# Tensor-engine issue order around the second layer-norm's row centring and the layer-2 block matmuls

A Trainium2 kernel in raw Bass, reviewed for correctness before it was run.

## The reference

~~~python
import numpy as np
import jax
import jax.numpy as jnp
def _softmax(x, axis=-1):
    return jax.nn.softmax(x, axis=axis)
def _gelu(x):
    return jax.nn.gelu(x, approximate=True)
def _silu(x):
    return jax.nn.silu(x)
def _sigmoid(x):
    return jax.nn.sigmoid(x)
def _layernorm(x, axis=-1, eps=1e-05):
    m = jnp.mean(x, axis=axis, keepdims=True)
    v = jnp.var(x, axis=axis, keepdims=True)
    return (x - m) / jnp.sqrt(v + eps)
def _scatter_add(tgt, idx, src, axis=0):
    return tgt.at[idx].add(src)
def _segment_sum(src, seg, n):
    return jax.ops.segment_sum(src, seg, n)
kernel_name = 'mk_adj_preln_d2_adj_r2_4e5a16'
def setup_inputs(seed: int=0):
    np.random.seed(seed)
    _w = jnp.asarray
    def _rec_inputs():
        import jax
        import jax.numpy as jnp
        _gk = jax.random.key(seed)
        x = -0.000929 + 1 * jax.random.normal(jax.random.fold_in(_gk, 1), (8192, 128), jnp.float32)
        _w = (1.0 + jnp.arange(8192, dtype=jnp.float32)) ** (-0.5)
        _w = _w / _w.mean()
        _pij = jnp.clip(0.000488281 * _w[:, None] * _w[None, :], 0.0, 1.0)
        _a = jax.random.uniform(jax.random.fold_in(_gk, 2), (8192, 8192)) < _pij
        _a = jnp.logical_or(_a, jnp.eye(8192, dtype=bool))
        _af = _a.astype(jnp.float32)
        _af = _af * jax.random.uniform(jax.random.fold_in(_gk, 3), (8192, 8192), jnp.float32, 0.05, 1)
        adj = _af
        return (x, adj)
    x, adj = _rec_inputs()
    def _L0_gnn_setup():
        import jax, jax.numpy as jnp
        import numpy as np
        CUTOFF = 0.5
        key = jax.random.key(seed)
        k_z, k_d, k_w, k_mu, k_sg = jax.random.split(key, 5)
        N, D_IN, D_OUT = (4096, 128, 128)
        z = jax.random.normal(k_z, (N, D_IN), dtype=jnp.float32)
        dist_matrix = jax.random.uniform(k_d, (N, N), dtype=jnp.float32)
        W = jax.random.normal(k_w, (D_IN, D_OUT), dtype=jnp.float32)
        B = jnp.zeros((D_OUT,), dtype=jnp.float32)
        mu = jax.random.normal(k_mu, (1,), dtype=jnp.float32)
        sigma = jax.random.normal(k_sg, (1,), dtype=jnp.float32)
        return {'z': z, 'dist_matrix': dist_matrix, 'W': W, 'B': B, 'mu': mu, 'sigma': sigma}
    _L0_gnn_all = _L0_gnn_setup()
    _L0_gnn_in = {k: v for k, v in _L0_gnn_all.items() if k in ('W', 'B', 'mu', 'sigma')}
    del _L0_gnn_all
    def _L1_gnn_setup():
        import jax, jax.numpy as jnp
        import numpy as np
        N = 4096
        C_IN = 128
        C_OUT = 128
        key = jax.random.key(seed)
        k1, k2, k3, k4 = jax.random.split(key, 4)
        x = jax.random.normal(k1, (N, C_IN), dtype=jnp.float32)
        adj = jax.random.uniform(k2, (N, N), dtype=jnp.float32)
        mask = jax.random.uniform(k3, (N, N), dtype=jnp.float32)
        W = jax.random.normal(k4, (C_OUT, C_IN), dtype=jnp.float32) * (1.0 / np.sqrt(C_IN))
        return {'x': x, 'adj': adj, 'mask': mask, 'W': W}
    _L1_gnn_all = _L1_gnn_setup()
    _L1_gnn_in = {k: v for k, v in _L1_gnn_all.items() if k in ('W',)}
    del _L1_gnn_all
    return {'x': x, 'adj': adj, 'L0_gnn_W': _L0_gnn_in['W'], 'L0_gnn_B': _L0_gnn_in['B'], 'L0_gnn_mu': _L0_gnn_in['mu'], 'L0_gnn_sigma': _L0_gnn_in['sigma'], 'L1_gnn_W': _L1_gnn_in['W']}
def reference(x, adj, L0_gnn_W, L0_gnn_B, L0_gnn_mu, L0_gnn_sigma, L1_gnn_W):
    import jax
    import jax.numpy as jnp
    def _L0_gnn_ref(z, dist_matrix, W, B, mu, sigma):
        import jax, jax.numpy as jnp
        import numpy as np
        CUTOFF = 0.5
        N = dist_matrix.shape[0]
        h = z @ W + B
        mask = (dist_matrix < CUTOFF) & ~jnp.eye(N, dtype=bool)
        r = jnp.where(mask, dist_matrix, 1.0)
        sens = jnp.exp(-(1.0 / r - 1.0 / mu[0]) ** 2 / (2.0 * sigma[0] ** 2))
        S = jnp.where(mask, sens, 0.0)
        return S @ h
    def _L1_gnn_ref(x, adj, mask, W):
        import jax, jax.numpy as jnp
        import numpy as np
        N = 4096
        C_IN = 128
        C_OUT = 128
        n = adj.shape[0]
        adj_eff = adj * mask + jnp.eye(n, dtype=adj.dtype)
        h = jnp.einsum('nc,oc->no', x, W)
        return jnp.matmul(adj_eff, h)
    h = jnp.maximum(_layernorm(x, axis=-1), 0.0)
    x = x + _L0_gnn_ref(h, adj, L0_gnn_W, L0_gnn_B, L0_gnn_mu, L0_gnn_sigma)
    h = jnp.maximum(_layernorm(x, axis=-1), 0.0)
    x = x + _L1_gnn_ref(h, adj, adj, L1_gnn_W)
    return x
_drawn_inputs = setup_inputs
def setup_inputs(seed=0):
    import zlib
    import numpy as np
    out = dict(_drawn_inputs(seed))
    spreads = {'L0_gnn_B': (0.0, 0.8)}
    factors = {'L0_gnn_W': 7.581}
    for name, (base, spread) in spreads.items():
        noise = np.random.default_rng([zlib.crc32(name.encode()), seed]).standard_normal(out[name].shape)
        drawn = base * np.exp(spread * noise) if base else spread * noise
        out[name] = jnp.asarray(drawn.astype(out[name].dtype))
    for name, factor in factors.items():
        out[name] = (out[name] * factor).astype(out[name].dtype)
    return out
~~~

## The kernel before

This version passed the check below.

~~~python
from contextlib import ExitStack
import concourse.bass as bass
from concourse import mybir
ALU = mybir.AluOpType
ACT = mybir.ActivationFunctionType
F32 = mybir.dt.float32
F32R = mybir.dt.float32r
P = 128
D = 128
N = 8192
CHUNK = 512
NC = N // CHUNK
G = CHUNK // P
TILE = G * CHUNK
A_RING = 8
S_RING = 7
XA_RING = 4
LN_EPS = 1e-5
CUTOFF = 0.5
TINY = 2.0 ** -60
QUOTA = [0, 10] + [12] * 13
S_STEPS = NC * NC
H2_STEP = 6
END_ROWS = [12, 13, 0, 1, 2, 3, 4, 5, 6, 7, 8, 9, 10, 11, 14, 15]
KEPT = [(12, 12), (12, 13), (13, 13)]
OPEN = 4
LAST = S_STEPS - NC
DENSE_RING = 3
DENSE_SLOT = LAST % S_RING
SPLIT_STEP = {10: 3, 11: 3, 13: 5, 12: 7, 14: 12, 15: 16}
SPLIT_AT = {i: [J for J in SPLIT_STEP if SPLIT_STEP[J] == i] for i in SPLIT_STEP.values()}
SPLIT_ORDER = list(SPLIT_STEP)
EVAC = 3
EVAC_STEPS = 3
WIDE_STEP = 6
EVAC_WIDE = 6
AHEAD = 2
STEAL = 0.5
class Chain:
    def __init__(self, row, sources, final):
        self.row, self.sources, self.final = row, sources, final
class Item:
    def __init__(self, row, source, chain, step):
        self.row, self.source, self.chain, self.step = row, source, chain, step
        self.own = chain is None
def slots_of(c):
    if c == 1:
        n = QUOTA[1]
        first = H2_STEP - 1
        return [first + k * (NC - first) // n for k in range(n)]
    if c < NC - 1:
        n = QUOTA[c]
        return [(2 * k + 1) * NC // (2 * n) for k in range(n)]
    n = NC * NC - 2 * NC + 1 - sum(QUOTA) - len(KEPT)
    return [(2 * k + 1) * NC // (2 * n) for k in range(n)]
def next_chain(c, places, done):
    found = None
    late = c == 1 or places[0] >= H2_STEP
    limit = c if late and c < NC - 1 else c - 1
    for row in range(NC):
        if row == c or row == c - 1 and not late:
            continue
        left = [J for J in range(limit) if (row, J) not in done]
        if not left:
            continue
        key = -(STEAL * (row > c) + 1 / len(left)), -row if row < c else row
        if found is None or key > found[0]:
            found = key, row, left
    return found
def make_plan():
    done, chains, items, order = set(KEPT), [], [], [list(range(NC))]
    for c in range(1, NC):
        places = slots_of(c)
        own = [J for J in range(c) if (c, J) not in done][-len(places):]
        steps = sorted({i for i in places if i < NC})
        own_at = {steps[(2 * k + 1) * len(steps) // (2 * len(own))]: J for k, J in enumerate(own)}
        own_at.pop(max(own_at))
        own_at[NC - 1 if NC - 1 in steps else steps[-1]] = own[-1]
        if c == NC - 1:
            own_at = {J: J for J in own}
        done.update((c, J) for J in own)
        free, picked, taken = [], [], set()
        for i in places:
            if i in own_at and i not in taken:
                taken.add(i)
                picked.append((i, c, own_at[i], None))
            else:
                free.append(i)
        while free:
            _, row, left = next_chain(c, free, done)
            left = left[:len(free)]
            chain = Chain(row, left, False)
            chains.append(chain)
            done.update((row, J) for J in left)
            picked += [(i, row, J, chain) for i, J in zip(free, left)]
            free = free[len(left):]
        rest = iter(J for J in range(NC) if J not in own)
        order.append([own_at[i] if i in own_at else next(rest) for i in range(NC)])
        picked.sort(key=lambda p: p[0])
        if c == NC - 1:
            for i in steps:
                here = [n for n, p in enumerate(picked) if p[0] == i]
                own_here = [n for n in here if picked[n][3] is None]
                if own_here:
                    picked.insert(here[len(here) // 2], picked.pop(own_here[0]))
        items += [Item(row, J, chain, c * NC + i) for i, row, J, chain in picked]
    done -= set(KEPT)
    ends = [Chain(row, [J for J in range(NC) if (row, J) not in done], True) for row in END_ROWS]
    chains += ends
    tail = [(ch, J) for ch in ends[:OPEN] for J in ch.sources[:-1]] + [(ch, ch.sources[-1]) for ch in ends[:OPEN]]
    tail += [(ch, J) for ch in ends[OPEN:] for J in ch.sources]
    items += [Item(ch.row, J, ch, S_STEPS + k) for k, (ch, J) in enumerate(tail)]
    for k, ch in enumerate(chains):
        ch.index = k
        begin = min(it.step for it in items if it.chain is ch)
        ch.wide = begin >= LAST + WIDE_STEP
        ch.bank = (k - len(chains) + NC) % OPEN if ch.wide else k % 2
    return chains, items, order
CHAINS, ITEMS, ORDER = make_plan()
STEPS = ITEMS[-1].step + 1
AT_STEP = [[] for _ in range(STEPS + 8)]
for m, it in enumerate(ITEMS):
    it.m = m
    AT_STEP[it.step].append(it)
LOADS = []
S_LOAD = [None] * S_STEPS
for s in range(STEPS):
    if s < S_STEPS:
        S_LOAD[s] = len(LOADS)
        LOADS.append((s, None))
    for it in AT_STEP[s]:
        if it.own:
            it.load = S_LOAD[s]
            LOADS[it.load] = (s, it)
        else:
            it.load = len(LOADS)
            LOADS.append((None, it))
SPLITS = [it for it in ITEMS if it.step >= LAST + SPLIT_STEP.get(it.source, STEPS) and it.row != it.source
          and it.m % 3 != 0]
for it in ITEMS:
    it.split = None
for r, it in enumerate(SPLITS):
    it.split = r
Q_COUNT = {"dve": 0, "act": 0}
for it in ITEMS:
    if it.step >= S_STEPS - NC:
        it.by = "act"
    else:
        it.by = "act" if it.m % (5 if it.step < 4 * NC else 4) == 3 and it.row != it.source else "dve"
    it.late = it.row == it.source and it.step >= S_STEPS - NC
    if it.row == it.source:
        it.by = "dve"
    Q_COUNT[it.by] += 1
    it.squares = Q_COUNT[it.by]
def slot_of(t):
    return t % S_RING if t < LAST else DENSE_SLOT + (t - LAST) % DENSE_RING
for it in ITEMS:
    peers = [x for x in ITEMS if x.chain is it.chain and x.row == it.row]
    it.first, it.last = it is peers[0], it is peers[-1]
LATE = [it.m for it in ITEMS if it.late]
OWN_LAST = {it.row: it.m for it in ITEMS if it.own and it.last}
for ch in CHAINS:
    mine = [it for it in ITEMS if it.chain is ch]
    ch.begin, ch.end, ch.first_m, ch.last_m = mine[0].step, mine[-1].step, mine[0].m, mine[-1].m
    ch.before = [x for x in CHAINS[:ch.index] if x.row == ch.row]
EVENTS = sorted([(ch.end + 2 + (S_STEPS if ch.final else 0), 1, ch.row, ch) for ch in CHAINS]
                + [(NC * (c + 1) + 5, 0, c, None) for c in range(NC)], key=lambda e: e[:3])
BEFORE, LATEST = {}, {}
for _, _, row, ch in EVENTS:
    BEFORE[(row, ch)] = LATEST.get(row)
    LATEST[row] = (row, ch)
def first_item(step):
    return [it.m for it in ITEMS if it.step >= step][0]
EVAC_AFTER, EVAC_AT, TRANSFERS = {}, {}, []
for ch in CHAINS:
    if ch.end + EVAC_STEPS < LAST:
        ch.evac = first_item(ch.end + EVAC_STEPS) - 0.5
        EVAC_AT.setdefault(ch.end + EVAC_STEPS, []).append(ch)
    else:
        ch.evac = max(ch.last_m + (EVAC_WIDE if ch.wide else EVAC), CHAINS[ch.index - 1].evac)
        if ch.wide:
            ch.evac = min([ch.evac] + [o.first_m - AHEAD for o in CHAINS[ch.index + 1:] if o.bank == ch.bank])
        EVAC_AFTER.setdefault(min(ch.evac, len(ITEMS)), []).append(ch)
    TRANSFERS.append((ch.evac + 0.2, 0, ch.index))
    ch.after = [o for o in CHAINS[:ch.index] if o.bank == ch.bank]
for c in range(NC):
    TRANSFERS.append((first_item(NC * (c + 1) + 5) + 0.1, 2, c))
TRANSFERS.sort()
def gnn_program(nc, xT, adjT, W0, B0, mu, sigma, W1T, outT):
    with ExitStack() as ctx:
        def sb(name, shape):
            return ctx.enter_context(nc.sbuf_tensor(name, shape, F32))
        def bank(name):
            return ctx.enter_context(nc.psum_tensor(name, [P, CHUNK], F32))
        def sem(name):
            return ctx.enter_context(nc.semaphore(name))
        h1 = sb("h1", [P, NC * G, D])
        h2 = sb("h2", [P, NC * G, D])
        rings = sb("rings", [P, (A_RING + S_RING) * TILE])
        a_ring, s_ring = 0, A_RING
        rings_at = nc.sbuf_base - 4 * (A_RING + S_RING) * TILE
        h1_at = rings_at - 8 * NC * G * D
        def over(name, shape, place):
            return nc.alloc_sbuf_tensor_at(name, shape, F32R, offset=place)
        def slot_at(ring, slot):
            return rings_at + 4 * (ring + slot) * TILE
        low_ring = [over(f"low{n}", [P, TILE], slot_at(a_ring, n)) for n in range(A_RING)]
        high_ring = [over(f"high{n}", [P, TILE], slot_at(s_ring, (DENSE_SLOT + DENSE_RING + n) % S_RING))
                     for n in range(3)]
        h_parts_at = slot_at(s_ring, (DENSE_SLOT + DENSE_RING + 3) % S_RING)
        h2_high, h2_low = {}, {}
        for n, J in enumerate(SPLIT_ORDER):
            place = h_parts_at + 8 * n * G * D if n < 2 else h1_at + 8 * (n - 2) * G * D
            h2_high[J] = over(f"h2_high{J}", [P, G, D], place)
            h2_low[J] = over(f"h2_low{J}", [P, G, D], place + 4 * G * D)
        x_buf = [sb(f"x_buf{n}", [D, CHUNK]) for n in range(2)]
        xa_buf = [sb(f"xa_buf{n}", [D, CHUNK]) for n in range(XA_RING)]
        node_buf = x_buf + xa_buf[2:]
        square_buf = [sb("square_buf", [D, CHUNK]), xa_buf[0]]
        normed_buf = [sb("normed_buf", [D, CHUNK]), xa_buf[1]]
        y_buf = sb("y_buf", [D, CHUNK])
        rstd_columns = sb("rstd_columns", [P, NC * G])
        bias_rows = sb("bias_rows", [P, D])
        w0 = sb("w0", [D, D])
        w1 = sb("w1", [D, D])
        centre_w = sb("centre_w", [D, D])
        mean_of = sb("mean_of", [D, D])
        eye = sb("eye", [P, P])
        small = sb("small", [P, 16])
        mu_c, sigma_c, inv_mu, neg_2c, var2, inv_var2, neg_k, c_sq, exp_bias, tiny_c, eps_c = (
            small[:, n:n + 1] for n in range(11))
        p_l1 = [bank("p_l1a"), bank("p_l1b")]
        p_own = [bank("p_own0"), bank("p_own1")]
        p_x = [bank("p_x0"), bank("p_x1")]
        p_stat = bank("p_stat")
        p_proj = bank("p_proj")
        p_chain = p_x + [p_own[0], p_l1[0]]
        p_node_stat = [p_stat, p_x[0], p_x[1], p_own[1]]
        p_node_proj = [p_proj, p_own[0]]
        a_loaded = [sem(f"a_loaded{n}") for n in range(A_RING)]
        node_loaded = [sem(f"node_loaded{n}") for n in range(4)]
        x_loaded = [sem("x_loaded0"), sem("x_loaded1")]
        weights_loaded = sem("weights_loaded")
        params_loaded = sem("params_loaded")
        param_step = sem("param_step")
        eye_zeroed = sem("eye_zeroed")
        eye_ready = sem("eye_ready")
        diag_marked = sem("diag_marked")
        premasked = sem("premasked")
        ln_done = sem("ln_done")
        recip_done = sem("recip_done")
        squared = sem("squared")
        sens_done = sem("sens_done")
        s_used = sem("s_used")
        q_plain = sem("q_plain")
        q_by = {"dve": sem("q_by_dve"), "act": sem("q_by_act")}
        late_squared = sem("late_squared")
        q_used = sem("q_used")
        high_ready = sem("high_ready")
        low_ready = sem("low_ready")
        h_high_done = sem("h_high_done")
        h_split = sem("h_split")
        node_centred = sem("node_centred")
        node_squared = sem("node_squared")
        node_var = sem("node_var")
        node_log = sem("node_log")
        node_rstd = sem("node_rstd")
        node_relu = sem("node_relu")
        node_projected = sem("node_projected")
        h1_ready = sem("h1_ready")
        x1_added = sem("x1_added")
        row_centred = sem("row_centred")
        row_squared = sem("row_squared")
        row_var = sem("row_var")
        row_log = sem("row_log")
        row_rstd = sem("row_rstd")
        row_relu = sem("row_relu")
        row_projected = sem("row_projected")
        h2_ready = sem("h2_ready")
        y_ready = sem("y_ready")
        y_stored = sem("y_stored")
        xa_added = sem("xa_added")
        end_loaded = sem("end_loaded")
        end_added = sem("end_added")
        end_stored = sem("end_stored")
        xa_stored = [sem(f"xa_stored{n}") for n in range(XA_RING)]
        def tile(ring, slot):
            return rings[:, (ring + slot) * TILE:(ring + slot + 1) * TILE]
        def block_of(ring, slot, g):
            start = (ring + slot) * TILE + g * CHUNK
            return rings[:, start:start + CHUNK]
        def diagonal(ring, slot):
            start = (ring + slot) * TILE
            v = rings[:, start:start + G * (CHUNK + P)]
            return v.rearrange("p (g n) -> p g n", g=G)[:, :, 0:P]
        HALVES = (slice(0, CHUNK // 2), slice(CHUNK // 2, CHUNK))
        def columns(dram, c):
            return dram[:, c * CHUNK:(c + 1) * CHUNK]
        def a_rounds(load):
            return 16 * (load // A_RING + 1)
        block = ctx.enter_context(nc.Block())
        @block.sync
        def _(sp):
            def load_tile(n):
                if n >= A_RING:
                    s, it = LOADS[n - A_RING]
                    if it is not None:
                        sp.wait_ge(q_used, it.m + 1)
                    else:
                        sp.wait_ge(premasked, s + 1)
                s, it = LOADS[n]
                row, J = (s // NC, ORDER[s // NC][s % NC]) if s is not None else (it.row, it.source)
                sp.dma_start(tile(a_ring, n % A_RING), adjT[row * NC + J, :, :]).then_inc(
                    a_loaded[n % A_RING], 16)
            def load_nodes(n):
                if n >= 4:
                    sp.wait_ge(node_centred, n - 3)
                sp.dma_start(node_buf[n % 4][:, :], columns(xT, n)).then_inc(node_loaded[n % 4], 16)
            def load_residual(c):
                if c < 2:
                    sp.wait_ge(node_centred, NC)
                else:
                    sp.wait_ge(row_centred, c - 1)
                if c == 2:
                    sp.wait_ge(y_stored, 16)
                if c > 2:
                    sp.wait_ge(y_ready, c - 2)
                sp.dma_start(x_buf[c % 2][:, :], columns(xT, c)).then_inc(x_loaded[c % 2], 16)
            load_tile(0)
            load_nodes(0)
            load_nodes(1)
            load_tile(1)
            sp.dma_start(mu_c, mu.partition_broadcast(P)).then_inc(params_loaded, 16)
            sp.dma_start(sigma_c, sigma.partition_broadcast(P)).then_inc(params_loaded, 16)
            load_nodes(2)
            sp.dma_start(w0[:, :], W0).then_inc(weights_loaded, 16)
            sp.dma_start(w1[:, :], W1T).then_inc(weights_loaded, 16)
            sp.dma_start(bias_rows[:, :], B0.partition_broadcast(P)).then_inc(weights_loaded, 16)
            n = 2
            for s in range(STEPS):
                c, i = divmod(s, NC)
                if s == NC + 1:
                    load_residual(0)
                if i == 9 and 1 <= c < NC:
                    load_residual(c)
                if s < S_STEPS and S_LOAD[s] >= n:
                    load_tile(S_LOAD[s])
                    n = S_LOAD[s] + 1
                for it in AT_STEP[s]:
                    if it.load >= n:
                        load_tile(it.load)
                        n = it.load + 1
                if s + 1 < NC and s >= 2:
                    load_nodes(s + 1)
            last = CHAINS[-1]
            before = BEFORE[(last.row, last)][1]
            sp.wait_ge(y_stored, 16 * NC)
            if before is not None:
                sp.wait_ge(xa_stored[before.index % XA_RING], 16 * (before.index // XA_RING + 1))
            sp.dma_start(y_buf[:, :], columns(outT, last.row)).then_inc(end_loaded, 16)
            sp.wait_ge(end_added, 1)
            sp.dma_start(columns(outT, last.row)[:, HALVES[0]], y_buf[:, HALVES[0]]).then_inc(end_stored, 16)
        @block.tensor
        def _(pe):
            def l1(t):
                c, i = divmod(t, NC)
                J = ORDER[c][i]
                if c == 0:
                    pe.wait_ge(h1_ready, J + 1)
                if i == 0 and c >= 2:
                    pe.wait_ge(x1_added, c - 1)
                pe.wait_ge(sens_done, t + 1)
                for g in range(G):
                    last = pe.matmul(p_l1[c % 2][:, :], h1[:, J * G + g, :], block_of(s_ring, slot_of(t), g),
                                     start=(i == 0 and g == 0), stop=(i == NC - 1 and g == G - 1))
                last.then_inc(s_used, 1)
            def l2_split(it):
                out = p_own[it.row % 2] if it.own else p_chain[it.chain.bank]
                pe.wait_ge(h_split, SPLIT_ORDER.index(it.source) + 1)
                pe.wait_ge(low_ready, it.split + 1)
                for g in range(G):
                    high = high_ring[it.split % 3][:, g * CHUNK:(g + 1) * CHUNK]
                    low = low_ring[it.load % A_RING][:, g * CHUNK:(g + 1) * CHUNK]
                    h_high, h_low = h2_high[it.source][:, g, :], h2_low[it.source][:, g, :]
                    pe.matmul(out[:, :], h_high, high, start=(it.first and g == 0), stop=False)
                    pe.matmul(out[:, :], h_high, low, start=False, stop=False)
                    last = pe.matmul(out[:, :], h_low, high, start=False, stop=(it.last and g == G - 1))
                last.then_inc(q_used, 1)
            def l2(it):
                if it.first and it.own:
                    if it.row >= 3:
                        pe.wait_ge(y_ready, it.row - 2)
                elif it.first and it.chain.after:
                    pe.wait_ge(xa_added, it.chain.after[-1].index + 1)
                elif it.first and it.chain.bank == 2:
                    pe.wait_ge(y_ready, NC - 2)
                elif it.first and it.chain.bank == 3:
                    pe.wait_ge(x1_added, NC - 1)
                if it.split is not None:
                    l2_split(it)
                    return
                pe.wait_ge(h2_ready, it.source + 1)
                pe.wait_ge(q_by[it.by], it.squares)
                out = p_own[it.row % 2] if it.own else p_chain[it.chain.bank]
                for g in range(G):
                    last = pe.matmul(out[:, :], h2[:, it.source * G + g, :], block_of(a_ring, it.load % A_RING, g),
                                     start=(it.first and g == 0), stop=(it.last and g == G - 1))
                last.then_inc(q_used, 1)
            def centre_nodes(n):
                pe.wait_ge(node_loaded[n % 4], 16 * (n // 4 + 1))
                if n >= 4:
                    pe.wait_ge(node_rstd, n - 3)
                pe.matmul(p_node_stat[n % 4][:, :], centre_w[:, :], node_buf[n % 4][:, :], start=True,
                          stop=True).then_inc(node_centred, 1)
            def node_variances(n):
                pe.wait_ge(node_squared, n + 1)
                for g in range(G):
                    last = pe.matmul(p_node_stat[n % 4][:, g:g + 1],
                                     square_buf[n % 2][:, g * P:(g + 1) * P], mean_of[:, 0:1],
                                     start=True, stop=True)
                last.then_inc(node_var, 1)
            def project_nodes(n):
                pe.wait_ge(node_relu, n + 1)
                if n == 0:
                    pe.wait_ge(weights_loaded, 48)
                if n >= 2:
                    pe.wait_ge(h1_ready, n - 1)
                for g in range(G):
                    last = pe.matmul(p_node_proj[n % 2][:, g * P:(g + 1) * P],
                                     normed_buf[n % 2][:, g * P:(g + 1) * P], w0[:, :],
                                     start=True, stop=True)
                last.then_inc(node_projected, 1)
            def centre_row(c):
                pe.wait_ge(x1_added, c + 1)
                if c >= 1:
                    pe.wait_ge(row_rstd, c)
                pe.matmul(p_stat[:, :], centre_w[:, :], x_buf[c % 2][:, :], start=True,
                          stop=True).then_inc(row_centred, 1)
            def variance_row(c):
                pe.wait_ge(row_squared, c + 1)
                for g in range(G):
                    last = pe.matmul(p_stat[:, g:g + 1], square_buf[0][:, g * P:(g + 1) * P], mean_of[:, 0:1],
                                     start=True, stop=True)
                last.then_inc(row_var, 1)
            def project_row(c):
                pe.wait_ge(row_relu, c + 1)
                if c >= 1:
                    pe.wait_ge(h2_ready, c)
                for g in range(G):
                    last = pe.matmul(p_proj[:, g * P:(g + 1) * P],
                                     normed_buf[0][:, g * P:(g + 1) * P], w1[:, :],
                                     start=True, stop=True)
                last.then_inc(row_projected, 1)
            pe.wait_ge(param_step, 4)
            centre_nodes(0)
            for s in range(NC):
                if s + 1 < NC:
                    centre_nodes(s + 1)
                if s >= 2:
                    project_nodes(s - 2)
                if s >= 4:
                    l1(s - 4)
                node_variances(s)
            project_nodes(NC - 2)
            l1(NC - 4)
            project_nodes(NC - 1)
            for t in range(NC - 3, NC):
                l1(t)
            for s in range(NC + 3, STEPS + 8):
                c, i = divmod(s, NC)
                if i == 4 and NC - 1 <= c <= NC:
                    centre_row(c - 1)
                if i == 6 and NC - 1 <= c <= NC:
                    project_row(c - 1)
                    if c == NC:
                        variance_row(c - 1)
                if s - 3 < S_STEPS:
                    l1(s - 3)
                if i == 3 and c < NC - 1:
                    centre_row(c - 1)
                if i == 4 and c < NC - 1:
                    project_row(c - 1)
                if s - 1 < STEPS:
                    for it in AT_STEP[s - 1]:
                        l2(it)
                if i == 4 and c < NC - 1 or i == 6 and c == NC - 1:
                    variance_row(c - 1)
        @block.vector
        def _(dve):
            steps = [0]
            def small_step(instruction):
                steps[0] += 1
                instruction.then_inc(param_step, 1)
                dve.wait_ge(param_step, steps[0])
            dve.memset(eye[:, :], 0.0).then_inc(eye_zeroed, 1)
            small_step(dve.memset(tiny_c, TINY))
            small_step(dve.memset(mean_of[:, :], 1.0 / D))
            small_step(dve.memset(eps_c, LN_EPS))
            dve.wait_ge(eye_ready, 1)
            small_step(dve.tensor_tensor(centre_w[:, :], eye[:, :], mean_of[:, :], ALU.subtract))
            def constants():
                dve.wait_ge(params_loaded, 32)
                small_step(dve.reciprocal(inv_mu, mu_c))
                small_step(dve.tensor_scalar(neg_2c, inv_mu, -2.0, None, ALU.mult))
                small_step(dve.tensor_tensor(var2, sigma_c, sigma_c, ALU.mult))
                small_step(dve.tensor_scalar(var2, var2, 2.0, None, ALU.mult))
                small_step(dve.reciprocal(inv_var2, var2))
                small_step(dve.tensor_scalar(neg_k, inv_var2, -1.0, None, ALU.mult))
                small_step(dve.tensor_tensor(c_sq, inv_mu, inv_mu, ALU.mult))
                small_step(dve.tensor_tensor(exp_bias, c_sq, neg_k, ALU.mult))
            marks = [0]
            def add_eye(ring, slot):
                d = diagonal(ring, slot)
                return dve.tensor_tensor(d, d, eye[:, :].unsqueeze(1).to_broadcast([P, G, P]), ALU.add)
            def premask(t):
                c, i = divmod(t, NC)
                load = S_LOAD[t]
                slot = load % A_RING
                dve.wait_ge(a_loaded[slot], a_rounds(load))
                if ORDER[c][i] == c:
                    add_eye(a_ring, slot).then_inc(diag_marked, 1)
                    marks[0] += 1
                    dve.wait_ge(diag_marked, marks[0])
                if t >= LAST + DENSE_RING:
                    dve.wait_ge(s_used, t - DENSE_RING + 1)
                elif t >= S_RING:
                    dve.wait_ge(s_used, t - S_RING + 1)
                dve.scalar_tensor_tensor(out=tile(s_ring, slot_of(t)), in0=tile(a_ring, slot), scalar=CUTOFF,
                                         in1=tile(a_ring, slot), op0=ALU.is_lt,
                                         op1=ALU.mult).then_inc(premasked, 1)
            def square(t):
                dve.wait_ge(recip_done, t + 1)
                v = tile(s_ring, slot_of(t))
                dve.scalar_tensor_tensor(out=v, in0=v, scalar=neg_2c, in1=v, op0=ALU.add,
                                         op1=ALU.mult).then_inc(squared, 1)
            plain = [0]
            def square_adj(it):
                slot = it.load % A_RING
                dve.wait_ge(a_loaded[slot], a_rounds(it.load))
                if it.own:
                    dve.wait_ge(premasked, LOADS[it.load][0] + 1)
                a = tile(a_ring, slot)
                squares = dve.tensor_tensor(a, a, a, ALU.mult)
                if it.row == it.source:
                    squares.then_inc(q_plain, 1)
                    plain[0] += 1
                    dve.wait_ge(q_plain, plain[0])
                    squares = add_eye(a_ring, slot)
                squares.then_inc(q_by["dve"], 1)
            def add_late_eye(it):
                dve.wait_ge(late_squared, LATE.index(it.m) + 1)
                add_eye(a_ring, it.load % A_RING).then_inc(q_by["dve"], 1)
            def halves(it):
                squares = tile(a_ring, it.load % A_RING)
                high = high_ring[it.split % 3]
                dve.wait_ge(q_by[it.by], it.squares)
                if it.split < 3:
                    dve.wait_ge(s_used, LAST)
                else:
                    dve.wait_ge(q_used, SPLITS[it.split - 3].m + 1)
                dve.tensor_copy(high[:, :], squares).then_inc(high_ready, 1)
                dve.wait_ge(high_ready, it.split + 1)
                dve.tensor_tensor(low_ring[it.load % A_RING][:, :], squares, high[:, :].bitcast(F32),
                                  ALU.subtract).then_inc(low_ready, 1)
            def split_h2(J):
                n = SPLIT_ORDER.index(J)
                dve.wait_ge(s_used, LAST if n < 2 else LAST + 2 * (n - 1))
                dve.wait_ge(h2_ready, J + 1)
                rows = slice(J * G, (J + 1) * G)
                dve.tensor_copy(h2_high[J][:, :, :], h2[:, rows, :]).then_inc(h_high_done, 1)
                dve.wait_ge(h_high_done, n + 1)
                dve.tensor_tensor(h2_low[J][:, :, :], h2[:, rows, :], h2_high[J][:, :, :].bitcast(F32),
                                  ALU.subtract).then_inc(h_split, 1)
            def relu_nodes(n):
                dve.wait_ge(node_centred, n + 1)
                if n >= 2:
                    dve.wait_ge(node_projected, n - 1)
                dve.tensor_scalar(normed_buf[n % 2][:, :], p_node_stat[n % 4][:, :], 0.0, None,
                                  ALU.max).then_inc(node_relu, 1)
            def keep_h1(n):
                dve.wait_ge(node_projected, n + 1)
                dve.wait_ge(node_rstd, n + 1)
                if n == 0:
                    dve.wait_ge(weights_loaded, 48)
                for g in range(G):
                    block_n = n * G + g
                    last = dve.scalar_tensor_tensor(
                        out=h1[:, block_n, :], in0=p_node_proj[n % 2][:, g * P:(g + 1) * P],
                        scalar=rstd_columns[:, block_n:block_n + 1], in1=bias_rows[:, :],
                        op0=ALU.mult, op1=ALU.add)
                last.then_inc(h1_ready, 1)
            def add_x1(c):
                dve.wait_ge(s_used, (c + 1) * NC)
                dve.wait_ge(x_loaded[c % 2], 16 * (c // 2 + 1))
                dve.tensor_tensor(x_buf[c % 2][:, :], p_l1[c % 2][:, :], x_buf[c % 2][:, :],
                                  ALU.add).then_inc(x1_added, 1)
            def relu_row(c):
                dve.wait_ge(row_centred, c + 1)
                if c >= 1:
                    dve.wait_ge(row_projected, c)
                dve.tensor_scalar(normed_buf[0][:, :], p_stat[:, :], 0.0, None,
                                  ALU.max).then_inc(row_relu, 1)
            def keep_h2(c):
                dve.wait_ge(row_projected, c + 1)
                dve.wait_ge(row_rstd, c + 1)
                scale = rstd_columns[:, c * G:(c + 1) * G].unsqueeze(2).to_broadcast([P, G, D])
                dve.tensor_tensor(h2[:, c * G:(c + 1) * G, :],
                                  p_proj[:, :].rearrange("p (g n) -> p g n", g=G), scale,
                                  ALU.mult).then_inc(h2_ready, 1)
            def add_y(c):
                dve.wait_ge(x1_added, c + 1)
                if c >= 2:
                    dve.wait_ge(y_stored, 16 * c)
                dve.wait_ge(q_used, OWN_LAST[c] + 1)
                dve.tensor_tensor(y_buf[:, :], p_own[c % 2][:, :], x_buf[c % 2][:, :],
                                  ALU.add).then_inc(y_ready, 1)
            def add_chain(ch):
                k = ch.index
                buf = xa_buf[k % XA_RING]
                if ch is CHAINS[-1]:
                    dve.wait_ge(end_loaded, 16)
                    dve.wait_ge(q_used, ch.last_m + 1)
                    for half in HALVES:
                        dve.tensor_tensor(y_buf[:, half], p_chain[ch.bank][:, half], y_buf[:, half],
                                          ALU.add).then_inc(end_added, 1)
                    return
                dve.wait_ge(q_used, ch.last_m + 1)
                if k >= XA_RING:
                    dve.wait_ge(xa_stored[k % XA_RING], 16 * (k // XA_RING))
                elif k >= 2:
                    dve.wait_ge(node_centred, NC)
                dve.tensor_copy(buf[:, :], p_chain[ch.bank][:, :]).then_inc(xa_added, 1)
            def row_steps(c, i):
                if c > NC:
                    return
                fast, end = c < NC - 1, c == NC
                if i == (4 if end else 3):
                    add_x1(c - 1)
                if i == (4 if fast else 6 if end else 5):
                    relu_row(c - 1)
                if i == (5 if end else 5) and c >= 2:
                    add_y(c - 1)
                if i == (6 if fast else 8 if end else 8):
                    keep_h2(c - 1)
                    if c == NC:
                        split_h2(NC - 1)
            for s in range(STEPS + 8):
                c, i = divmod(s, NC)
                if 2 <= s < S_STEPS + 2:
                    square(s - 2)
                dense = LAST <= s < S_STEPS
                if s < S_STEPS and not dense:
                    premask(s)
                if c >= 1:
                    row_steps(c, i)
                for ch in EVAC_AT.get(s, []):
                    add_chain(ch)
                for J in SPLIT_AT.get(s - LAST, []):
                    if s < S_STEPS:
                        split_h2(J)
                for it in AT_STEP[s]:
                    if dense and it is AT_STEP[s][0]:
                        premask(s)
                    if it.by == "dve" and not it.late:
                        square_adj(it)
                    if it.m and ITEMS[it.m - 1].late:
                        add_late_eye(ITEMS[it.m - 1])
                    if it.m and ITEMS[it.m - 1].split is not None:
                        halves(ITEMS[it.m - 1])
                    for ch in EVAC_AFTER.get(it.m, []):
                        add_chain(ch)
                    if it.m == len(ITEMS) - 1:
                        if it.late:
                            add_late_eye(it)
                        if it.split is not None:
                            halves(it)
                        for ch in EVAC_AFTER.get(it.m + 1, []):
                            add_chain(ch)
                if 3 <= s < NC + 3:
                    keep_h1(s - 3)
                if s < NC:
                    relu_nodes(s)
                    if s == 1:
                        constants()
        @block.scalar
        def _(act):
            act.preload_act_table_set("natural_log_exp_and_others")
            act.wait_ge(param_step, 3)
            def log(t):
                act.wait_ge(premasked, t + 1)
                v = tile(s_ring, slot_of(t))
                act.activation(v, v, ACT.Ln, bias=tiny_c).then_inc(ln_done, 1)
            def reciprocal(t):
                act.wait_ge(ln_done, t + 1)
                v = tile(s_ring, slot_of(t))
                act.activation(v, v, ACT.Exp, scale=-1.0).then_inc(recip_done, 1)
            def sensitivity(t):
                act.wait_ge(squared, t + 1)
                v = tile(s_ring, slot_of(t))
                act.activation(v, v, ACT.Exp, bias=exp_bias, scale=neg_k).then_inc(sens_done, 1)
            def square_adj(it):
                slot = it.load % A_RING
                act.wait_ge(a_loaded[slot], a_rounds(it.load))
                if it.own:
                    act.wait_ge(premasked, LOADS[it.load][0] + 1)
                a = tile(a_ring, slot)
                squares = act.activation(a, a, ACT.Square)
                if it.late:
                    squares.then_inc(late_squared, 1)
                else:
                    squares.then_inc(q_by["act"], 1)
            def square_nodes(n):
                act.wait_ge(node_relu, n + 1)
                if n >= 2:
                    act.wait_ge(node_var, n - 1)
                act.activation(square_buf[n % 2][:, :], p_node_stat[n % 4][:, :],
                               ACT.Square).then_inc(node_squared, 1)
            def rstd_nodes(n):
                v = rstd_columns[:, n * G:(n + 1) * G]
                act.wait_ge(node_var, n + 1)
                act.activation(v, p_node_stat[n % 4][:, 0:G], ACT.Ln, bias=eps_c).then_inc(node_log, 1)
                act.wait_ge(node_log, n + 1)
                act.activation(v, v, ACT.Exp, scale=-0.5).then_inc(node_rstd, 1)
            def square_row(c):
                act.wait_ge(row_relu, c + 1)
                if c >= 1:
                    act.wait_ge(row_var, c)
                act.activation(square_buf[0][:, :], p_stat[:, :], ACT.Square).then_inc(row_squared, 1)
            def rstd_row(c):
                act.wait_ge(row_var, c + 1)
                if c == 0:
                    act.wait_ge(h1_ready, NC)
                v = rstd_columns[:, c * G:(c + 1) * G]
                act.activation(v, p_stat[:, 0:G], ACT.Ln, bias=eps_c).then_inc(row_log, 1)
                act.wait_ge(row_log, c + 1)
                act.activation(v, v, ACT.Exp, scale=-0.5).then_inc(row_rstd, 1)
            def row_steps(s):
                c, i = divmod(s, NC)
                fast = c < NC - 1
                if i == (4 if fast else 5) and c <= NC:
                    square_row(c - 1)
                if i == (5 if fast else 7) and c <= NC:
                    rstd_row(c - 1)
            for s in range(STEPS + 8):
                c, i = divmod(s, NC)
                if 1 <= s < S_STEPS + 1:
                    reciprocal(s - 1)
                if s == 2:
                    act.wait_ge(param_step, 12)
                dense = LAST <= s < S_STEPS
                if 2 <= s < S_STEPS + 2:
                    sensitivity(s - 2)
                if s < S_STEPS and not dense:
                    log(s)
                if c >= 1:
                    row_steps(s)
                for it in AT_STEP[s]:
                    if it.by == "act" or it.late:
                        square_adj(it)
                if dense:
                    log(s)
                if s < NC:
                    square_nodes(s)
                if 1 <= s < NC + 1:
                    rstd_nodes(s - 1)
            act.wait_ge(end_added, 2)
            act.dma_start(columns(outT, CHAINS[-1].row)[:, HALVES[1]], y_buf[:, HALVES[1]]).then_inc(end_stored, 16)
            act.wait_ge(end_stored, 32)
            for k in range(XA_RING):
                act.wait_ge(xa_stored[k], 16 * len(CHAINS[k:-1:XA_RING]))
            act.wait_ge(y_stored, 16 * NC)
        @block.gpsimd
        def _(pool):
            pool.wait_ge(eye_zeroed, 1)
            pool.affine_select(out=eye[:, :], in_=eye[:, :], compare_op=ALU.not_equal, fill=1.0, base=0,
                               pattern=[[-1, P]], channel_multiplier=1).then_inc(eye_ready, 1)
            def wait_before(row, ch):
                if BEFORE[(row, ch)] is None:
                    return ALU.bypass
                _, other = BEFORE[(row, ch)]
                if other is None:
                    pool.wait_ge(y_stored, 16 * (row + 1))
                else:
                    pool.wait_ge(xa_stored[other.index % XA_RING], 16 * (other.index // XA_RING + 1))
                return ALU.add
            def store_y(c):
                if c == 0:
                    pool.wait_ge(x1_added, 1)
                else:
                    pool.wait_ge(y_ready, c)
                how = wait_before(c, None)
                pool.dma_start(columns(outT, c), (x_buf[0] if c == 0 else y_buf)[:, :],
                               accum_op=how).then_inc(y_stored, 16)
            def store_chain(ch):
                pool.wait_ge(xa_added, ch.index + 1)
                how = wait_before(ch.row, ch)
                pool.dma_start(columns(outT, ch.row), xa_buf[ch.index % XA_RING][:, :],
                               accum_op=how).then_inc(xa_stored[ch.index % XA_RING], 16)
            for _, kind, n in TRANSFERS:
                if kind == 0:
                    if CHAINS[n] is not CHAINS[-1]:
                        store_chain(CHAINS[n])
                else:
                    store_y(n)
def kernel(x, adj, L0_gnn_W, L0_gnn_B, L0_gnn_mu, L0_gnn_sigma, L1_gnn_W):
    import numpy as np
    import concourse.bacc as bacc
    from concourse.bass_utils import run_bass_kernel_spmd
    tiles = np.asarray(adj).reshape(NC, CHUNK, NC, G, P).transpose(0, 2, 4, 3, 1)
    arrays = {
        "xT": np.ascontiguousarray(np.asarray(x).T),
        "adjT": np.ascontiguousarray(tiles).reshape(NC * NC, P, TILE),
        "W0": np.ascontiguousarray(L0_gnn_W),
        "B0": np.ascontiguousarray(L0_gnn_B),
        "mu": np.ascontiguousarray(L0_gnn_mu),
        "sigma": np.ascontiguousarray(L0_gnn_sigma),
        "W1T": np.ascontiguousarray(np.asarray(L1_gnn_W).T),
    }
    nc = bacc.Bacc("TRN2", target_bir_lowering=False, num_devices=1)
    args = [nc.dram_tensor(name, a.shape, mybir.dt.from_np(a.dtype), kind="ExternalInput").ap()
            for name, a in arrays.items()]
    outT = nc.dram_tensor("outT", (D, N), F32, kind="ExternalOutput").ap()
    gnn_program(nc, *args, outT)
    r = run_bass_kernel_spmd(nc, [arrays], core_ids=[0])
    return np.ascontiguousarray(r.results[0]["outT"].T)
~~~

## The change

In the steady part of the tensor-engine loop, the centring matmul for a finished row needs the vector engine's residual add, which is issued in the same step. The change issues the layer-2 matmuls already queued for that step before the centring matmul, so that the tensor engine has work while it waits for `x1_added`. Arithmetic, buffers, banks and semaphores are meant to stay the same. The rows handled at the end of the program keep their own order.

~~~diff
--- before.py
+++ after.py
@@ -475,15 +475,15 @@
                     if c == NC:
                         variance_row(c - 1)
                 if s - 3 < S_STEPS:
                     l1(s - 3)
-                if i == 3 and c < NC - 1:
-                    centre_row(c - 1)
                 if i == 4 and c < NC - 1:
                     project_row(c - 1)
                 if s - 1 < STEPS:
                     for it in AT_STEP[s - 1]:
                         l2(it)
+                if i == 3 and c < NC - 1:
+                    centre_row(c - 1)
                 if i == 4 and c < NC - 1 or i == 6 and c == NC - 1:
                     variance_row(c - 1)
         @block.vector
         def _(dve):
~~~

## The check

The check is the build for the chip, then a run in the instruction-level simulator with its race detector on. The run must end, and the outputs must be finite and agree with the reference within bounds. The ways it can end:

A. it passes
B. a data race: two accesses to the same memory (SBUF, PSUM or DRAM) that nothing orders, a PSUM bank conflict among them
C. a semaphore race: a wait that different increments can meet, or an increment or clear that is not ordered with a wait and can change what the wait sees
D. deadlock or hang: instructions wait on each other for ever, whether the build finds the cycle, the simulator stops, or the run times out
E. NaN or inf turns up in an output or on the way
F. wrong values: finite, but they differ from the reference by more than the check allows
G. a read of memory that was never written or still holds another tile's data, or an access out of bounds
H. the build refuses the kernel: no space, an operand or instruction that the hardware rules do not allow, or a check of the builder such as low-precision accumulation
I. the chip stops the program with an error

## The review, before the run

The edit moves `centre_row(c - 1)` behind the `l2(it)` loop at steps `(c, 3)` with `c < NC - 1`. Only two PE orderings change. Layer-2 items of step `(c, 2)` no longer run behind the wait `x1_added >= c`. `row_centred` now also waits for those items.

**Which items are affected.** For c = 2..14 the quota is 12, and `(2 * k + 1) * NC // (2 * n)` gives places 0, 2, 3, 4, 6, 7, 8, 10, 11, 12, 14, 15. Exactly one item therefore crosses per row. For c = 1 the places run from 5 to 14, so nothing crosses. Rows 14 and 15 use the `i == 4` branch, which is untouched.

**Deadlock, the main risk.** DVE `relu_row(c - 1)` at `(c, 4)` waits for `row_centred`. A cycle needs the crossing item to depend on something DVE or ACT issues at or after that point.
- `q_by`: the square is issued at step `(c, 2)` on DVE or ACT. DVE's relu and ACT's `square_row` both come at `(c, 4)`.
- `h2_ready`: source c-1 would need `project_row(c - 1)` at PE `(c, 4)`, which already followed this item in the old code. Own source c-1 is placed at step 15, and `limit` is c-1 while a free place is below `H2_STEP`.
- `y_ready >= row - 2` needs `add_y(c - 2)`, issued at DVE `(c-1, 5)`.
- `xa_added` is the closest call. Chains alternate two banks, so chain k waits for the copy-out of chain k-2, issued at `ch.end + EVAC_STEPS`. A copy-out at `(c, 4)` would sit behind `relu_row` and close a cycle, but that needs chain k-2 to end at `(c, 1)` or later. The item before `(c, 2)` is at `(c, 0)`. If chain k-1 is that single item, k-2 ends no later than `(c-1, 15)`. Its copy-out is then at `(c, 2)`, two steps before the relu.
- - That `add_chain` may wait for `xa_stored` of chain k-6. The Pool queue ahead of it holds only earlier transfers. `store_y(c - 1)` is keyed to `(c, 5)` and lies behind it.
- Loads: DVE also runs `premask` for `(c, 4)` before the relu. Eight loads back from that tile is at latest the load of step `(c-1, 15)`, whose layer-2 matmul, if it has one, is at PE `(c, 0)`. Of `row_centred`, `load_residual(c)` at `(c, 9)` needs only a count of `c - 1`.
- `add_x1(c - 1)` at DVE `(c, 3)` needs `s_used >= c * NC`, given by `l1` at PE `(c, 2)`. It does not need the crossing item.

**Races from lost ordering.** The l2 operands have their own waits: `h2_ready` for `h2`, `q_by` for the `a_ring` tile, and `y_ready` or `xa_added` for the bank. Rows 1 and 2 and the first two chains have no bank wait. Their banks were last read in the node phase, and PE has already waited for `h1_ready` 16, which follows `node_rstd` 16. None of this used the centring wait.

`q_used` no longer implies that `centre_row(c - 1)` has read `x_buf` or written `p_stat`. The next load into that `x_buf` waits for `row_centred` and `y_ready` explicitly. `p_stat` is guarded by `row_centred`, `row_relu`, `row_squared`, `row_var` and `row_rstd`.

**Reused buffers.** `normed_buf[0]` and `square_buf[0]` are guarded by `row_projected` and `row_var`. `xa_buf[0]` and `xa_buf[1]` alias the node buffers, but PE reads those before any l2. Safe.

**Counts.** `row_centred` still rises 16 times: rows 0..13 here and rows 14 and 15 in the tail branch. `q_used` still rises in item order, so waits on `it.m + 1` keep their meaning. Each semaphore keeps one incrementing engine.

**PSUM accumulation.** Per the Trainium skill's PSUM page, a start matmul clears written-bits only in its own bank. `p_stat` is separate from `p_x`, `p_own` and `p_l1`, so centring after a part-finished l2 group harms nothing. Order within each group is unchanged, so the sums are too.

**Shapes, dtypes and space.** Unchanged. `variance_row` stays after the centring, at `(c, 4)`.

The place that deserves the least trust is the `xa_added` wait against `relu_row`. It holds because there is no item at step 1 and at most one item per step.

Chances: A 95%, B 1.5%, C 0.5%, D 2%, E 0.2%, F 0.4%, G 0.2%, H 0.1%, I 0.1%.

Forecast: A

## The result

The version passed the check.

## An earlier try

An earlier version of this change failed with a semaphore race:

~~~text
SemaphoreRace: DVE (I-4785) waits for semaphore $100 a_loaded0 >= 16, which can be met by SP (I-76) (incremented it to 16) and also by SP (I-79) (incremented it to 64): on hardware the wait may pass after either.
~~~

From that version to this one:

~~~diff
--- before.py
+++ after.py
@@ -245,8 +245,6 @@
         param_step = sem("param_step")
         eye_zeroed = sem("eye_zeroed")
         eye_ready = sem("eye_ready")
-        first_marked = sem("first_marked")
-        first_premasked = sem("first_premasked")
         diag_marked = sem("diag_marked")
         premasked = sem("premasked")
         ln_done = sem("ln_done")
@@ -299,7 +297,7 @@
         def columns(dram, c):
             return dram[:, c * CHUNK:(c + 1) * CHUNK]
         def a_rounds(load):
-            return 16 * (load // A_RING + (G if load % A_RING == 0 else 1))
+            return 16 * (load // A_RING + 1)
         block = ctx.enter_context(nc.Block())
         @block.sync
         def _(sp):
@@ -328,10 +326,8 @@
                 if c > 2:
                     sp.wait_ge(y_ready, c - 2)
                 sp.dma_start(x_buf[c % 2][:, :], columns(xT, c)).then_inc(x_loaded[c % 2], 16)
+            load_tile(0)
             load_nodes(0)
-            for g in range(G):
-                sp.dma_start(block_of(a_ring, 0, g),
-                             adjT[0, :, g * CHUNK:(g + 1) * CHUNK]).then_inc(a_loaded[0], 16)
             load_nodes(1)
             load_tile(1)
             sp.dma_start(mu_c, mu.partition_broadcast(P)).then_inc(params_loaded, 16)
@@ -480,13 +476,13 @@
                         variance_row(c - 1)
                 if s - 3 < S_STEPS:
                     l1(s - 3)
-                if i == 3 and c < NC - 1:
-                    centre_row(c - 1)
                 if i == 4 and c < NC - 1:
                     project_row(c - 1)
                 if s - 1 < STEPS:
                     for it in AT_STEP[s - 1]:
                         l2(it)
+                if i == 3 and c < NC - 1:
+                    centre_row(c - 1)
                 if i == 4 and c < NC - 1 or i == 6 and c == NC - 1:
                     variance_row(c - 1)
         @block.vector
@@ -516,16 +512,6 @@
             def add_eye(ring, slot):
                 d = diagonal(ring, slot)
                 return dve.tensor_tensor(d, d, eye[:, :].unsqueeze(1).to_broadcast([P, G, P]), ALU.add)
-            def premask_first():
-                for g in range(G):
-                    dve.wait_ge(a_loaded[0], 16 * (g + 1))
-                    v = block_of(a_ring, 0, g)
-                    marks = v[:, g * P:(g + 1) * P]
-                    dve.tensor_tensor(marks, marks, eye[:, :], ALU.add).then_inc(first_marked, 1)
-                    dve.wait_ge(first_marked, g + 1)
-                    piece = dve.scalar_tensor_tensor(out=block_of(s_ring, 0, g), in0=v, scalar=CUTOFF, in1=v,
-                                                     op0=ALU.is_lt, op1=ALU.mult)
-                    piece.then_inc(first_premasked if g < G - 1 else premasked, 1)
             def premask(t):
                 c, i = divmod(t, NC)
                 load = S_LOAD[t]
@@ -663,9 +649,7 @@
                 if 2 <= s < S_STEPS + 2:
                     square(s - 2)
                 dense = LAST <= s < S_STEPS
-                if s == 0:
-                    premask_first()
-                elif s < S_STEPS and not dense:
+                if s < S_STEPS and not dense:
                     premask(s)
                 if c >= 1:
                     row_steps(c, i)
@@ -702,15 +686,6 @@
         def _(act):
             act.preload_act_table_set("natural_log_exp_and_others")
             act.wait_ge(param_step, 3)
-            def log_first():
-                for g in range(G):
-                    if g < G - 1:
-                        act.wait_ge(first_premasked, g + 1)
-                    else:
-                        act.wait_ge(premasked, 1)
-                    v = block_of(s_ring, 0, g)
-                    piece = act.activation(v, v, ACT.Ln, bias=tiny_c)
-                piece.then_inc(ln_done, 1)
             def log(t):
                 act.wait_ge(premasked, t + 1)
                 v = tile(s_ring, slot_of(t))
@@ -775,9 +750,7 @@
                 dense = LAST <= s < S_STEPS
                 if 2 <= s < S_STEPS + 2:
                     sensitivity(s - 2)
-                if s == 0:
-                    log_first()
-                elif s < S_STEPS and not dense:
+                if s < S_STEPS and not dense:
                     log(s)
                 if c >= 1:
                     row_steps(s)
~~~

## Which parts matter

Each of these was run through the same check:

- the change without its part at lines 479 to 480 (from `if i == 3 and c < NC - 1:`) of the kernel before: failed with a data race ("PsumBankConflict: PSUM bank conflict (core 0): DVE READ(p_stat) and the earlier PE WRITE(p_stat) both use PSUM bank 6, partitions 0-31, and nothing orders them: the earlier instruction is PE instruction #214 and engine DVE is only synchronized with PE instructions through #213. Two engines may not access one 2048-byte PSUM bank within the same 32-partition quadrant at the same time, reads included and whether or not their bytes overlap (here partitions 0-127 on PE and 0-127 on DVE): the bank is one single-ported RAM per partition and the hardware does no")
- the change without its part at lines 486 to 486 (from `if i == 4 and c < NC - 1 or i == 6 and c == NC - 1:`) of the kernel before: deadlocked ("DeadlockException: Deadlock detected! / simulate(): machine quiescent with 46 timeline(s) still parked — deadlock: /   core 0 I-1357: parked on DeviceAcquire { device: Engine { engine: PE, component: WAIT_STAGE }, role: OTHER, parts: DeviceParts { mask: 65535, mode: 0 } }")

## Why

**What changed in practice.** Items of step `(c, 2)` are issued on PE at `(c, 3)`. `QUOTA` is 12 for c = 2..14, and `slots_of` then gives places 0, 2, 3, 4, 6 and so on. One item per such c, 13 in all, now runs ahead of `centre_row(c - 1)`. At c = 1 the places start at 5, so nothing crosses.

**No cycle through the centring.** In code order on PE, the crossing item stands first, then `centre_row(c - 1)`, then `project_row(c - 1)` at `(c, 4)`. On DVE, the item's square stands at `(c, 2)` at the latest, `add_x1` at `(c, 3)` and `relu_row` at `(c, 4)`. ACT's squares for step `(c, 2)` come before its `square_row` at `(c, 4)`. So `pe.wait_ge(q_by[it.by], it.squares)` is met by work that does not need `row_centred >= c`.

**The bank wait.** `pe.wait_ge(xa_added, it.chain.after[-1].index + 1)` needs the copy-out of the previous chain on that bank. It is issued on DVE at `ch.end + EVAC_STEPS`, with `EVAC_STEPS` 3. Even a chain that ended at `(c, 0)` would be copied out at `(c, 3)`, ahead of `relu_row`. A copy-out at `(c, 4)` would come after `row_steps` and close a cycle; the places allow none.

**No access lost its order.** The crossing item has its own waits: `h2_ready` for `h2`, `q_by` for the ring tile, `y_ready` or `xa_added` for a reused bank. `p_stat` stays in the chain `row_centred`, `row_relu`, `row_squared`, `row_var`, `row_rstd`.

**The deletion is needed.** Without it `centre_row` is called twice per row for rows 0..13. For row 0 the wait on `row_centred` in `relu_row` is then met by the first matmul, and nothing orders the second write of `p_stat` with the read in `relu_row`. The run reports this: "DVE READ(p_stat) and the earlier PE WRITE(p_stat)", with PE #214 unordered and DVE synchronised only through #213.

Counting one per matmul from 1, the node phase gives 16 + 64 + 64 and 64 for `l1(0)` to `l1(15)`, which is 208. `l1(16)` ends at 212, so the two calls at `(1, 3)` are #213 and #214. That numbering rule is inferred.

**The insertion is needed.** Without it no centring is left for rows 0..13. PE meets `project_row(0)` at `(1, 4)`, long before the remaining `centre_row` calls at `(15, 4)` and `(16, 4)`. It waits for `row_relu`. DVE's `relu_row(0)` waits for `row_centred >= 1`, which only those later calls would give. The run deadlocked; its text names I-1357 on PE but does not tie it to a line.

**A small slip.** Moving the centring to `i == 4` behind the l2 loop would put it behind `project_row(c - 1)`, which needs its result through `row_relu`. That also closes a cycle (not run).

**The earlier try.** It did not contain this reordering. It loaded the first tile with four DMAs on `a_loaded[0]` and waited for 16, 32, 48 and 64. The checker found that 16 could also be met by the increment to 64. The Trainium skill's page "DMA: Bandwidth & Descriptors" says the same of DMAs in flight on one semaphore. Here `load_tile(0)` is one DMA, and the next load on that semaphore follows a consumption wait.

**Not settled.** No run shown measures whether PE gains time. The margin of the `xa_added` wait comes from reading the plan, not from a run with other quotas.

## On a chip

The pass does not show that the chip finishes sooner; nothing shown times either version. The Trainium skill's page "PSUM — Partial Sum Buffer" says the hardware does not arbitrate bank collisions but raises an error, so a chip run rests on the same semaphores around `p_stat` that the race detector followed.

## The review in hindsight

The forecast was right. The deciding step was working out the places, "Exactly one item therefore crosses per row", and then asking of each of that item's waits whether DVE or ACT meets it before `(c, 4)`. That reduced the deadlock question to a short list, each entry with a step number.

The `xa_added` margin was stated rightly: a cycle needs a same-bank chain that ends at `(c, 1)` or later. One ending at `(c, 0)` would be copied out at `(c, 3)`, before `relu_row`.

Two side remarks are wrong, though harmless. "`xa_buf[0]` and `xa_buf[1]` alias the node buffers" is not what the code says: `node_buf = x_buf + xa_buf[2:]`, while `xa_buf[0]` and `xa_buf[1]` are the second `square_buf` and `normed_buf`. PE still reads those before any l2 item, so the conclusion stands.

"Each semaphore keeps one incrementing engine" is also false. `end_stored` is raised by a DMA from `sp` and one from `act`, and its only wait is for the total of 32. The change does not touch it.

## What to carry to other kernels

When a producer is moved later in one engine's in-order stream, list the items it now follows and check that everything they wait for is issued before the first consumer of that producer. Treat such a move as two halves: here the copy left behind gave an unordered PSUM write, and the missing copy gave a deadlock. Several DMAs in flight on one semaphore cannot be told apart by waits for partial counts, as the earlier try showed.
